# A change to a kernel

A Trainium2 kernel in raw Bass. Each change is traced through the code before it is run; then its result is given, and at the end why.

## The inputs

From the reference program:

~~~python
kernel_name = 'mk_decoder_preln_d2_seqx_r8_05be36'
~~~

The reference program's inputs, by name, type and shape:

~~~text
x: float32 [16, 64, 256]
ctx_1024: float32 [16, 64, 128]
mask_BxS2_bf1: bool [16, 64]
L0_attn_W_in: float32 [1280, 256]
L0_attn_W_dt: float32 [512, 128]
L0_attn_b_dt: float32 [512]
L0_attn_conv_w: float32 [512, 1, 4]
L0_attn_conv_b: float32 [512]
L0_attn_A_log: float32 [512, 16]
L0_attn_D_param: float32 [512]
L0_attn_W_out: float32 [256, 512]
L0_xattn_Wq: float32 [256, 2048]
L0_xattn_Wk: float32 [128, 2048]
L0_xattn_Wv: float32 [128, 2048]
L0_xattn_Wo: float32 [2048, 256]
L0_xattn_gq: float32 [128]
L0_xattn_gk: float32 [128]
L0_ffn_w_router: float32 [2, 256]
L0_ffn_w_fc: float32 [2, 1024, 256]
L0_ffn_w_proj: float32 [2, 256, 1024]
L1_attn_Wqkv: float32 [768, 256]
L1_attn_b_qkv: float32 [768]
L1_attn_Wout: float32 [256, 256]
L1_attn_b_out: float32 [256]
L1_xattn_Wq: float32 [256, 2048]
L1_xattn_Wk: float32 [128, 1024]
L1_xattn_Wv: float32 [128, 1024]
L1_xattn_Wo: float32 [2048, 256]
L1_ffn_w_gate: float32 [1024, 256]
L1_ffn_w_up: float32 [1024, 256]
L1_ffn_w_down: float32 [256, 1024]
~~~

## The kernel

This version passes the check below. Parts that the changes do not touch are left out, as marked.

~~~python
from contextlib import ExitStack
import concourse.bass as bass
from concourse import mybir
F32 = mybir.dt.float32
BF16 = mybir.dt.bfloat16
U8 = mybir.dt.uint8
ALU = mybir.AluOpType
ACT = mybir.ActivationFunctionType
AX = mybir.AxisListType
B, S, D = 16, 64, 256
TOK = B * S
NT = TOK // 128
KH = D // 128
HALF = TOK // 2
EPS = 1e-5
DI, DXB, DST, DCONV, DTR = 512, 64, 16, 4, 128
NK = DI // 128
CD, HD, NH = 128, 128, 16
NKV = 8
HID = 1024
HB = HID // 128
HDS = D // NH
# ... lines 23 to 25 left out
NEG = -1e30
# ... lines 27 to 30 left out
        self.sem, self.n = sem, 0
# ... lines 32 to 41 left out
def program(nc, io, out):
    ctx = ExitStack()
    with ctx:
        def sb(name, shape, dt=F32):
            return ctx.enter_context(nc.sbuf_tensor(name, shape, dt))
        sems = {}
        def sem(name):
            if name not in sems:
                sems[name] = ctx.enter_context(nc.semaphore(name))
            return sems[name]
        ident = sb("ident", [128, 128])
# ... lines 53 to 57 left out
        xnT = sb("xnT", [128, KH, TOK])
# ... lines 59 to 63 left out
        small = sb("small", [128, 160])
# ... lines 65 to 69 left out
        ps = ctx.enter_context(nc.psum_tensor("ps", [128, 8, 512], F32))
        region = {"A": sb("region_a", [128, 48 * 256]), "B": sb("region_b", [128, 48 * 256]),
                  "C": sb("region_c", [128, 64 * 256]), "D": sb("region_d", [128, 4 * 256])}
        m_rows = [nc.dram_tensor(f"m_rows{k}", (128, TOK), F32).ap() for k in range(NK)]
        def view(name, kb, shape, dt=F32, rows=128):
            size = 4 if dt == F32 else 2 if dt == BF16 else 1
            n = 1
            for d in shape:
                n *= d
            a = int(kb * 256)
            words = n * size // 4
            v = region[name][0:rows, a:a + words]
            if dt != F32:
                v = v.bitcast(dt)
            if len(shape) == 2:
                v = v.rearrange("p (a b) -> p a b", b=shape[1])
            if len(shape) == 3:
                v = v.rearrange("p (a b c) -> p a b c", b=shape[1], c=shape[2])
            return v
# ... lines 89 to 124 left out
        q_rows = view("B", 41, [HALF])
        wqk = view("C", 16, [NH, KH, CD])
        mask_add = view("C", 32, [B // 2, S])
        mask_f = view("C", 36, [B // 2, S])
        q_T = view("C", 40, [4, HALF])
        sm_t = view("C", 48, [B, S])
        sm_e = view("C", 52, [B, S])
        mask_u8 = view("C", 60, [B, S], U8)
        o_T = view("C", 56, [4, HALF])
# ... lines 134 to 142 stand in the diff
        a_bias = view("A", 40, [NH, S])
        a_bv = view("A", 44, [D])
        a_bo = view("A", 45, [D])
# ... lines 146 to 159 stand in the diff
        t_up_q = t_wq[1].rearrange("p (k n) -> p k n", k=KH)
        t_down_q = t_wq[2].rearrange("p (k n) -> p k n", k=HB)
        t_xr = view("C", 16, [NT, D])
        t_xq = view("C", 24, [NT, D], BF16)
        t_xqT = view("C", 28, [KH, TOK], BF16)
        t_h = [view("C", 32 + 4 * i, [HID]) for i in range(2)]
        t_gate = [view("C", 40 + 4 * i, [HID]) for i in range(2)]
        t_hq = [view("C", 48 + 2 * i, [HID], BF16) for i in range(2)]
        t_r = [view("C", 56 + 4 * i, [HID]) for i in range(2)]
        t_hqT = [view("C", 2 * i, [HB, 128], BF16) for i in range(2)]
        magic_col, unmagic_col = small[:, 40:41], small[:, 41:42]
        def tiles2(a):
            return ps[:, a, :].rearrange("p (t n) -> p t n", t=2)
        def pair(a):
            return ps[:, a:a + 2, :].rearrange("p a n -> p (a n)")
# ... lines 175 to 211 left out
        def _(sp):
            def load(dst, src, name):
                sp.dma_start(dst, src).then_inc(sem(name), 16)
# ... lines 215 to 260 left out
            sp.wait_ge(sem("ln_xn"), 2 * NT)
            for name, dst in (("f_router", f_router), ("f_fc", f_fc), ("f_proj", f_proj)):
                load(dst, io[name], "ld_f")
            sp.wait_ge(sem("ln_xn"), 3 * NT)
# ... lines 265 to 272 left out
            sp.wait_ge(sem("f_h"), 4 * HB)
            for i, name in enumerate(("t_gate", "t_up")):
                load(t_w[i], io[name], "ld_t")
            sp.wait_ge(sem("f_pr"), 4 * HB)
# ... lines 277 to 280 left out
            sp.wait_ge(sem("st_out"), 16 * NT)
        @block.gpsimd
        def _(pool):
            step = Counted(sem("pool_step"))
# ... lines 285 to 287 left out
            def softplus_poly(k):
                pool.wait_ge(sem("m_pa"), k)
                pool.tensor_tensor(m_poly, m_poly, m_e, ALU.add).then_inc(sem("m_pb"), 1)
# ... lines 291 to 314 left out
                    if n == 12:
                        softplus_sum(k + 1)
            pool.wait_ge(sem("ld_a"), 80)
            pool.wait_ge(sem("ln_xn"), 4 * NT)
            pool.tensor_tensor(x[:, :, :], x[:, :, :], a_bo.unsqueeze(1).to_broadcast([128, NT, D]), ALU.add)\
# ... lines 320 to 325 stand in the diff
                    step.on(pool.tensor_scalar(w, w, small[:, 19 + i:20 + i], 1.0, ALU.mult, ALU.min))
                    pool.wait_ge(step.sem, step.n)
                    step.on(pool.tensor_scalar(w, w, -1.0, MAGIC, ALU.max, ALU.add))
                    pool.wait_ge(step.sem, step.n)
                    pool.tensor_scalar(t_wq[i][:, HALF * c:HALF * c + HALF], w, MAGIC, None, ALU.subtract)\
                        .then_inc(sem("t_wq"), 1)
        @block.scalar
        def _(act):
            step = Counted(sem("act_step"))
            def after(ins):
                step.on(ins)
                act.wait_ge(step.sem, step.n)
            def ln_rstd(ln, g):
                act.wait_ge(sem("ln_var"), 4 * ln + g + 1)
                r = rstd[:, 2 * g:2 * g + 2]
                after(act.activation(r, mv[:, 2 * g:2 * g + 2, 1], ACT.Ln, bias=eps_col))
# ... lines 342 to 348 stand in the diff
                for g in range(4):
                    ln_turned(ln, g)
            def exp_tables():
                act.preload_act_table_set("natural_log_exp_and_others")
            exp_tables()
            act.wait_ge(sem("ready"), 1)
            norm_rows(0)
            act.wait_ge(sem("ld_par"), 32)
            act.activation(a_log[:, :, :], a_log[:, :, :], ACT.Exp).then_inc(sem("m_aexp"), 1)
# ... lines 358 to 360 left out
            def part0(src, rows):
                act.activation(m_part[0][0:rows], src[0:rows], ACT.Copy).then_inc(sem("m_p0"), 1)
            def part1(rows):
                act.wait_ge(sem("m_r1"), 1)
                act.activation(m_part[1][0:rows], m_rest[0:rows], ACT.Copy).then_inc(sem("m_p1"), 1)
            def c_rows(k):
                src = done("C", k)
                if k >= 1:
                    act.wait_ge(sem("st_rows"), 16 * k)
                act.activation(m_rowsT, src, ACT.Copy).then_inc(sem("m_cT"), 1)
            def step_in(k):
                src = done("dt", k)
# ... lines 373 to 376 left out
                act.activation(m_e, src, ACT.Abs, bias=mpar[:, k, 7:8]).then_inc(sem("m_ax"), 1)
            def step_exp(k):
                act.wait_ge(sem("m_ax"), k + 1)
                act.activation(m_e, m_e, ACT.Exp, scale=-1.0).then_inc(sem("m_ex"), 1)
# ... lines 381 to 388 left out
            def lags(q, parts=range(DCONV)):
                src = done("x", q).rearrange("p (b t) -> p b t", t=S)
                if q:
                    act.wait_ge(sem("m_conv"), 1)
                for lag in parts:
                    rows = slice(32 * lag, 32 * lag + 32)
# ... lines 395 to 403 left out
            act.activation(m_dtl, pair(0), ACT.Copy).then_inc(sem("m_dtl"), 1)
# ... lines 405 to 448 left out
            def cross(layer, beside):
                turns, tag = TURNS[layer], f"x{layer}"
                filled, freed = sem(tag + "_filled"), sem(tag + "_free_act")
                def bank(job):
                    w = turns[job][0]
                    act.wait_ge(filled, w + 1)
                    return ps[:, 6 + w % 2, :]
                def folded(i):
                    b = bank(("wvo", i, 0))
                    act.activation(wvo[:, 2 * i:2 * i + 2, :].rearrange("p a n -> p (a n)"), b,
                                   ACT.Copy).then_inc(freed, 1)
# ... lines 460 to 469 stand in the diff
                def queries(it, a):
                    b = bank(("q", it, a))
                    if layer == 0:
                        act.activation(q_sq[:, a, :], b, ACT.Square)
                        act.activation(q_T[:, a, :], b, ACT.Copy, scale=g_col).then_inc(freed, 1)
                    else:
                        act.activation(q_T[:, a, :], b, ACT.Copy).then_inc(freed, 1)
                def keys(it, a):
                    b = bank(("k", it, a))
                    act.activation(k_sq[:, a, :], b, ACT.Square)
                    act.activation(k_T[:, a, :], b, ACT.Copy).then_inc(freed, 1)
                def key_norms(it):
                    for c in range(2):
# ... lines 483 to 488 left out
                        act.activation(rn, rn, ACT.Exp, scale=-0.5).then_inc(sem("x0_rk"), 1)
                    act.activation(q_rows, bank(("qr", it, 0)), ACT.Copy).then_inc(freed, 1)
                def query_norms(it):
# ... lines 492 to 497 left out
                    act.activation(small[:, 112:128], lnq, ACT.Exp, scale=-0.5).then_inc(sem("x0_rq"), 1)
# ... lines 499 to 525 left out
            def hidden_squared(n):
                act.wait_ge(sem("f_leaky"), n + 1)
                if n >= 4:
                    act.wait_ge(sem("f_pr"), n - 3)
                act.activation(f_act[n % 4], f_leaky[n % 2], ACT.Square).then_inc(sem("f_act"), 1)
            def route_exp(half):
                cs = slice(4 * half, 4 * half + 4)
                act.wait_ge(sem("f_ld"), half + 1)
# ... lines 534 to 559 left out
            ln_rstd(2, 2)
            ln_rstd(2, 3)
            for n in range(3, 6):
                hidden_squared(n)
            ln_turned(2, 2)
            ln_turned(2, 3)
            for n in range(6, 4 * HB):
# ... lines 567 to 578 stand in the diff
                else:
                    act.activation(a_qh[0][:, half, cs], src, ACT.Identity, scale=parity[:, 0:1],
# ... lines 581 to 606 stand in the diff
                after(act.activation(r, mv[:, 2 * g:2 * g + 2, 1], ACT.Ln, bias=eps_col))
                act.activation(r, r, ACT.Exp, scale=-0.5).then_inc(sem("ln_rstd"), 1)
            def rounded_rows(g):
                act.wait_ge(sem("t_xs"), g)
                for t in (2 * g, 2 * g + 1):
                    last = act.activation(t_xr[:, t, :], xn[:, t, :], ACT.Identity, scale=small[:, 32 + t:33 + t],
# ... lines 613 to 628 left out
            for s in range(NT + 4):
# ... lines 630 to 655 left out
                if s >= 4:
# ... lines 657 to 660 left out
                    act.activation(t_hqT[t % 2], ps[:, 4 + 3 * (t % 2), :].bitcast(BF16)
                                   .rearrange("p (k n) -> p k n", k=HB), ACT.Copy).then_inc(sem("t_hT"), 1)
        @block.tensor
        def _(pe):
            def ln_turn(ln, g):
# ... lines 666 to 672 stand in the diff
                for g in range(4):
                    ln_turn(ln, g)
                pe.wait_ge(sem("ln_T"), 4 * ln + 4)
            pe.wait_ge(sem("ld_ident"), 16)
            norm_rows(0)
            pe.wait_ge(sem("ld_win"), 32)
            def project(pair_at, lhs, rows=128, rhs=None, halves=KH, cs=(0, 1)):
                for c in cs:
# ... lines 681 to 724 left out
            def out_rows(t, k):
                at = tiles2(6 + t // 2 if t < 4 else t // 2)[:, t % 2, :]
# ... lines 727 to 784 left out
            def cross(layer, beside):
# ... lines 786 to 788 left out
                def bank(job):
# ... lines 790 to 793 left out
                    return ps[:, 6 + w % 2, :]
                filled = sem(tag + "_filled")
                wv_h, wo_h = (wvT, wo) if layer == 0 else (wvT1, wo1)
                def fold(i):
                    b = bank(("wvo", i, 0))
                    for a in range(2):
                        h = 2 * i + a
                        last = pe.matmul(b[:, 256 * a:256 * a + 256], wv_h[:, h if layer == 0 else h // 2, :],
# ... lines 802 to 809 stand in the diff
                            for k in range(KH):
                                c = (2 * a + k) * 128
                                last = pe.matmul(b[:, c:c + 128], wqT1[:, 2 * i + a, 128 * k:128 * k + 128],
                                                 wkT1[:, i, :], start=True, stop=True)
                        last.then_inc(filled, 1)
                def cols(it):
                    return slice(it // 4 * HALF, it // 4 * HALF + HALF)
# ... lines 817 to 849 left out
                def scores(it):
# ... lines 851 to 853 left out
                    elif layer == 1:
                        pe.wait_ge(sem("t_ws"), 1)
# ... lines 856 to 867 left out
                def turn_probs(it):
                    pe.wait_ge(sem(tag + "_p"), it + 1)
                    for c in range(2):
                        b = bank(("pT", it, c))
                        for m in range(4):
                            at = 8 * c + 2 * m
# ... lines 874 to 931 left out
            def route(half):
                if half:
                    pe.wait_ge(sem("f_x"), 1)
                else:
                    pe.wait_ge(sem("ld_f"), 48)
                pe.wait_ge(sem("ln_T"), 4 * 2 + 2 * half + 2)
                for t in range(4):
                    for k in range(KH):
                        at = HALF * half + 128 * t
                        last = pe.matmul(ps[:, 0, 2 * t:2 * t + 2], xnT[:, k, at:at + 128], f_router[:, k, :],
                                         start=(k == 0), stop=(k == KH - 1))
                last.then_inc(sem("f_logit"), 1)
            def hidden(n):
                c, e, hb = n // (2 * HB), n // HB % 2, n % HB
                if n < 2:
                    pe.wait_ge(sem("x0_raw"), 8)
                    pe.wait_ge(sem("x0_c_free"), 14)
                elif n < 4:
                    pe.wait_ge(sem("x0_free_act"), TURNS[0][("o", 7, 3)][2])
                else:
                    pe.wait_ge(sem("f_leaky"), n - 3)
                if n == 2 * HB:
                    pe.wait_ge(sem("ln_T"), 4 * 2 + 4)
                for k in range(KH):
                    last = pe.matmul(ps[:, 4 + n % 4, :], f_fc[:, k, HID * e + 128 * hb:HID * e + 128 * hb + 128],
                                     xnT[:, k, c * HALF:c * HALF + HALF], start=(k == 0), stop=(k == KH - 1))
                last.then_inc(sem("f_h"), 1)
            def expert_out(n):
                e, hb = n // HB % 2, n % HB
                pe.wait_ge(sem("f_act"), n + 1)
                if n % (2 * HB) == 0:
# ... lines 963 to 968 stand in the diff
                    last = pe.matmul(tiles2(2 * e + t // 2)[:, t % 2, :], f_act[n % 4][:, 128 * t:128 * t + 128],
                                     f_proj[:, HB * e + hb, :], start=(hb == 0 and t % 2 == 0),
                                     stop=(hb == HB - 1), skip_group_check=True)
                last.then_inc(sem("f_pr"), 1)
            def beside_x0(it, at):
                if (it, at) == (0, "head 1"):
                    ln_turn(1, 2)
                    ln_turn(1, 3)
                if (it, at) == (4, "begin"):
                    pe.wait_ge(sem("ln_T"), 4 * 1 + 4)
# ... lines 979 to 981 left out
                if (it, at) == (7, "head 1"):
                    route(0)
                if (it, at) == (8, "turn"):
                    hidden(0)
                if (it, at) == (8, "context"):
                    hidden(1)
                if (it, at) == (9, "begin"):
                    expert_out(0)
                    hidden(2)
            pe.wait_ge(sem("ld_const"), 80)
# ... lines 992 to 1089 stand in the diff
                for k in range(KH):
                    for a in range(2):
                        last = pe.transpose(xt[:, k, 128 * a:128 * a + 128],
                                            t_xq[:, 2 * g + a, 128 * k:128 * k + 128], identb[:, :])
                last.then_inc(sem("t_xtr"), 1)
            def widen(t, w, at, name):
                for c in range(2):
                    for k in range(KH):
# ... lines 1098 to 1101 left out
            pe.wait_ge(sem("t_wq"), 12)
# ... lines 1103 to 1140 left out
        def _(dve):
            step = Counted(sem("dve_step"))
            def after(ins):
                step.on(ins)
                dve.wait_ge(step.sem, step.n)
            def ln_add(ln, g, ready=None):
                if ready is not None:
                    dve.wait_ge(ready, g + 1)
                    src = tiles2(6 + g) if ln == 1 and g < 2 else tiles2(g)
                    after(dve.tensor_tensor(x[:, 2 * g:2 * g + 2, :], src, x[:, 2 * g:2 * g + 2, :], ALU.add))
                for t in (2 * g, 2 * g + 1):
                    last = dve.bn_stats(stats[:, t, :], x[:, t, :])
                after(last)
                for t in (2 * g, 2 * g + 1):
                    last = dve.bn_aggr(mv[:, t, :], stats[:, t, :])
                last.then_inc(sem("ln_var"), 1)
            def ln_scale(ln, g):
                dve.wait_ge(sem("ln_rstd"), 4 * ln + g + 1)
                for t in (2 * g, 2 * g + 1):
                    dve.tensor_scalar(xn[:, t, :], x[:, t, :], mv[:, t, 0:1], rstd[:, t:t + 1],
                                      ALU.subtract, ALU.mult).then_inc(sem("ln_xn"), 1)
            def norm_rows(ln, ready=None):
                for g in range(4):
                    if ln == 0:
                        dve.wait_ge(sem(f"ld_rows{g}"), 16)
                    ln_add(ln, g, ready)
                    if g >= 1:
                        ln_scale(ln, g - 1)
                ln_scale(ln, 3)
# ... lines 1170 to 1196 left out
            def first_step():
# ... lines 1198 to 1202 left out
                dve.tensor_copy(m_rowsT, pair(proj_pair("C", 0))).then_inc(sem("m_cT"), 1)
# ... lines 1204 to 1213 left out
            def skip(k):
                dve.wait_ge(sem("m_y"), DST * (k + 1))
                dve.scalar_tensor_tensor(out=m_u[:, k, :], in0=m_u[:, k, :], scalar=mpar[:, k, 5:6], in1=pair(4),
                                         op0=ALU.mult, op1=ALU.add).then_inc(sem("m_yd"), 1)
# ... lines 1218 to 1220 left out
            for u in range(NK * DST):
# ... lines 1222 to 1230 left out
                dve.tensor_tensor(pair(2), pair(0), m_du, ALU.mult).then_inc(sem("m_dbu"), 1)
# ... lines 1232 to 1235 left out
                dve.tensor_tensor_scan(m_h[u % 3], m_da[u % 3].rearrange("p b t -> p (b t)"), pair(2), 0.0,
                                       ALU.mult, ALU.add).then_inc(sem("m_scan"), 1)
# ... lines 1238 to 1242 left out
            cs = [slice(c * HALF, c * HALF + HALF) for c in range(2)]
# ... lines 1244 to 1256 left out
            def cross(layer, beside):
# ... lines 1258 to 1310 left out
            def route(half):
                c = slice(4 * half, 4 * half + 4)
                dve.wait_ge(sem("f_logit"), half + 1)
                after(dve.tensor_copy(dlt[:, c], lg[:, :, 0]))
                dve.tensor_tensor(dlt[:, c], dlt[:, c], lg[:, :, 1], ALU.subtract).then_inc(sem("f_diff"), 1)
                dve.wait_ge(sem("f_diff"), half + 1)
                after(dve.tensor_scalar(mag[:, c], dlt[:, c], -1.0, None, ALU.mult))
                dve.tensor_tensor(mag[:, c], mag[:, c], dlt[:, c], ALU.max).then_inc(sem("f_ld"), 1)
                after(dve.tensor_scalar(pick[:, c], dlt[:, c], 0.0, None, ALU.is_ge))
            def route_weights(half):
                c = slice(4 * half, 4 * half + 4)
                dve.wait_ge(sem("f_e"), half + 1)
# ... lines 1323 to 1326 left out
            def leaky(n):
# ... lines 1328 to 1330 left out
                if n >= 2:
                    dve.wait_ge(sem("f_act"), n - 1)
                dve.tensor_tensor(f_leaky[n % 2], h, f_neg[n % 2], ALU.add).then_inc(sem("f_leaky"), 1)
            def add_expert(done):
                c, e = (done - 1) // 2, (done - 1) % 2
                dve.wait_ge(sem("f_pr"), HB * done)
# ... lines 1337 to 1341 left out
                last.then_inc(sem("f_x"), 1)
                dve.wait_ge(sem("f_x"), done)
            def beside_x0(it, at):
                if (it, at) == (5, "end"):
                    ln_add(2, 0, sem("x0_out"))
                    ln_add(2, 1, sem("x0_out"))
# ... lines 1348 to 1354 left out
            ln_add(1, 0, sem("m_out"))
            ln_add(1, 1, sem("m_out"))
# ... lines 1357 to 1361 left out
            last.then_inc(sem("a_qb"), 1)
            after(dve.tensor_tensor(g_col, gq_col, gk_col, ALU.mult))
            dve.tensor_scalar(g_col, g_col, QSCALE, None, ALU.mult).then_inc(sem("x0_g"), 1)
            ln_add(1, 2, sem("m_out"))
            ln_add(1, 3, sem("m_out"))
# ... lines 1367 to 1371 left out
            ln_add(2, 2, sem("x0_out"))
            ln_add(2, 3, sem("x0_out"))
            route_weights(0)
            leaky(3)
            ln_scale(2, 2)
            ln_scale(2, 3)
            for n in range(4, 4 * HB):
                leaky(n)
                if n == 14:
                    route(1)
                if n == 17:
# ... lines 1383 to 1434 stand in the diff
                by_batch = mask_u8[rows].rearrange("p (j r) k -> p r j k", r=2)[:, r]
                last = dve.tensor_copy(mask_f[rows], by_batch)
# ... lines 1437 to 1445 stand in the diff
            def added_rows(g):
                dve.wait_ge(sem("x1_out"), g + 1)
                after(dve.tensor_tensor(x[:, 2 * g:2 * g + 2, :], tiles2(g), x[:, 2 * g:2 * g + 2, :], ALU.add))
                for t in (2 * g, 2 * g + 1):
                    last = dve.bn_stats(stats[:, t, :], x[:, t, :])
# ... lines 1451 to 1454 left out
            def scaled_rows(g):
                c = slice(2 * g, 2 * g + 2)
                dve.wait_ge(sem("ln_rstd"), 4 * 5 + g + 1)
# ... lines 1458 to 1468 left out
            def row_scales(g):
                c = slice(2 * g, 2 * g + 2)
                dve.tensor_scalar(g_sc[:, c], xs[:, c], ws[:, 0:1], None, ALU.mult)
                dve.tensor_scalar(u_sc[:, c], xs[:, c], ws[:, 1:2], None, ALU.mult).then_inc(sem("t_sc"), 1)
# ... lines 1473 to 1490 left out
            for s in range(NT + 4):
# ... lines 1492 to 1496 left out
                if s < NT:
# ... lines 1498 to 1508 left out
                    dve.reciprocal(hr[:, c], hs[:, c]).then_inc(sem("t_hr"), 1)
# ... lines 1510 to 1515 left out
                if s >= 4:
                    t = s - 4
                    dve.wait_ge(sem("t_dn"), t + 1)
                    dve.scalar_tensor_tensor(out=x[:, t, :], in0=ps[:, 5 + t % 2, 0:D],
                                             scalar=dn[:, t:t + 1], in1=x[:, t, :],
                                             op0=ALU.mult, op1=ALU.add).then_inc(sem("y_done"), 1)
def layouts(i):
# ... lines 1523 to 1554 left out
    a_bias = np.where(causal, (slope[:, None] * pos[None, :])[None], NEG)
# ... lines 1556 to 1597 left out
~~~

## The check

Each version is built for the chip and then run in the instruction-level simulator with its race detector on. The run must end, and the outputs must be finite and agree with the reference within bounds. A version can fail by a data race, a semaphore race, a deadlock, NaN or inf, wrong values, a read of memory that it has not written, or a refusal by the build. The simulator fills memory that was never written with NaN and refuses most reads of bytes that still belong to an earlier tile. The race detector takes semaphore waits and drains, with what follows from them, as order. Queue order serves between TensorE's matmuls and transposes, except in the row-tile case below; on another engine it does not order a compute instruction's write after an earlier compute instruction's read, whatever the distance. It also counts as data races, when nothing orders them, two engines on one PSUM bank and 32-partition quadrant, reads included; two matmuls from different row tiles of one tiling mode into one bank and quadrant; and two Pool instructions in which different Q7 cores both read or both write the same 16 partitions, the cores being counted from each operand's start partition. A wait on an engine's compute instruction covers its earlier compute instructions. Most reads of SBUF or PSUM bytes last written under another tensor's name are refused, padding included.

## Change 1, to the kernel above

~~~diff
--- before.py
+++ after.py
@@ -134,9 +134,9 @@
         p_T = view("B", 44, [4, 256])
         f_fc = view("B", 0, [KH, 2 * HID])
         f_proj = view("B", 16, [2 * HB, D])
-        f_neg = [view("C", 16 + 2 * i, [HALF]) for i in range(2)]
-        f_leaky = [view("C", 20 + 2 * i, [HALF]) for i in range(2)]
-        f_act = [view("C", 24 + 2 * i, [HALF]) for i in range(4)]
+        f_neg = [view("C", 32 + 2 * i, [HALF]) for i in range(2)]
+        f_leaky = [view("C", 36 + 2 * i, [HALF]) for i in range(2)]
+        f_act = [view("C", 40 + 2 * i, [HALF]) for i in range(4)]
         f_router = view("B", 40, [KH, 2])
         a_wqkv = view("B", 32, [KH, 3 * D])
         a_wout = view("B", 38, [KH, D])
@@ -146,14 +146,17 @@
         a_qh = [view("C", 8 * i, [KH, TOK]) for i in range(2)]
         a_k = view("C", 16, [KH, TOK])
         a_v = view("C", 24, [NT, D])
-        a_t = [view("C", 32 + 4 * i, [2, NT, S]) for i in range(2)]
-        a_e = [view("C", 40 + 4 * i, [2, NT, S]) for i in range(2)]
-        a_pT = [view("C", 48 + 4 * i, [2, 4, 128]) for i in range(2)]
-        a_top = view("C", 56, [2, NT])
+        a_t = [view("C", 32 + 4 * i, [4, 4, S]) for i in range(2)]
+        a_e = [view("C", 40 + 4 * i, [4, 4, S]) for i in range(2)]
+        a_pT = [view("C", 48 + 4 * i, [4, 2, 128]) for i in range(2)]
+        a_top = view("C", 56, [4, 4])
         a_den = view("C", 57, [NT, NH])
-        a_o = view("C", 0, [NT, D])
-        a_oT = view("C", 8, [KH, TOK])
-        a_pairs = [(g, e, 8 * (g // 2) + 4 * (g % 2) + e) for g in range(4) for e in range(2)]
+        a_o = view("B", 24, [NT, D])
+        a_oT = view("D", 0, [KH, HALF])
+        def a_heads(i):
+            return slice(4 * (i % 4), 4 * (i % 4) + 4)
+        def ln_bank(ln, g):
+            return tiles2(2 + g % 2 if ln == 3 else g)
         t_w = [view("B", 8 * i, [2048]) for i in range(3)]
         t_wq = [view("B", kb, [2048], BF16) for kb in (24, 28, 40)]
         t_gate_q = t_wq[0].rearrange("p (k n) -> p k n", k=KH)
@@ -320,6 +323,7 @@
                 .then_inc(sem("a_bo"), 1)
             pool.wait_ge(sem("t_ws"), 1)
             pool.wait_ge(sem("x1_mask"), 1)
+            pool.wait_ge(sem("a_otr"), 4)
             for i in range(3):
                 for c in range(4):
                     w = t_w[i][:, HALF * c:HALF * c + HALF]
@@ -342,7 +346,7 @@
                 act.activation(r, r, ACT.Exp, scale=-0.5).then_inc(sem("ln_rstd"), 1)
             def ln_turned(ln, g):
                 act.wait_ge(sem("ln_tr"), 4 * ln + g + 1)
-                act.activation(xnT[:, :, 256 * g:256 * g + 256], tiles2(g), ACT.Copy).then_inc(sem("ln_T"), 1)
+                act.activation(xnT[:, :, 256 * g:256 * g + 256], ln_bank(ln, g), ACT.Copy).then_inc(sem("ln_T"), 1)
             def norm_rows(ln):
                 for g in range(4):
                     ln_rstd(ln, g)
@@ -460,10 +464,12 @@
                 if layer == 1:
                     for i in range(NH // 2):
                         folded(i)
+                        beside(-1, f"fold {i}")
                     for i in range(NH // 2):
                         b = bank(("wqk", i, 0))
                         act.activation(wqk[:, 2 * i:2 * i + 2].rearrange("p a b c -> p (a b c)"), b,
                                        ACT.Copy).then_inc(freed, 1)
+                        beside(-1, f"wqk {i}")
                 def exps(it):
                     act.wait_ge(sem(tag + "_shift"), it + 1)
                     act.activation(sm_e, sm_t, ACT.Exp).then_inc(sem(tag + "_exp"), 1)
@@ -567,12 +573,16 @@
                 hidden_squared(n)
                 if n == 2 * HB:
                     route_exp(1)
-            norm_rows(3)
-            act.wait_ge(sem("a_qb"), 1)
-            for n in range(8):
-                half, is_k, c = n // 4, n // 2 % 2, n % 2
+                if n == 21:
+                    ln_rstd(3, 0)
+                    ln_rstd(3, 1)
+                if n == 23:
+                    ln_turned(3, 0)
+                    ln_turned(3, 1)
+            def projected(n):
+                c, half, is_k = n // 4, n // 2 % 2, n % 2
                 act.wait_ge(sem("a_proj"), n + 1)
-                src, cs = ps[:, 4 + n % 4, :], slice(c * HALF, c * HALF + HALF)
+                src, cs = ps[:, 4 + n if n < 4 else 6 + n % 2, :], slice(c * HALF, c * HALF + HALF)
                 if is_k:
                     act.activation(a_k[:, half, cs], src, ACT.Identity, bias=qkb[:, 2 + half:3 + half])\
                         .then_inc(sem("a_qk"), 1)
@@ -581,26 +591,65 @@
                                    bias=qb_half[:, 0, half:half + 1])
                     act.activation(a_qh[1][:, half, cs], src, ACT.Identity, scale=parity[:, 1:2],
                                    bias=qb_half[:, 1, half:half + 1]).then_inc(sem("a_qk"), 1)
-            for i in range(NH // 2 + 1):
-                if i < NH // 2:
-                    act.wait_ge(sem("a_shift"), i + 1)
-                    if i >= 2:
-                        act.wait_ge(sem("a_tr"), 2 * (i - 1))
-                        act.wait_ge(sem("a_den"), i - 1)
-                    act.activation(a_e[i % 2], a_t[i % 2], ACT.Exp).then_inc(sem("a_exp"), 1)
-                if i >= 1:
-                    if i >= 3:
-                        act.wait_ge(sem("a_ctx"), i - 2)
-                    for a in range(2):
-                        act.wait_ge(sem("a_tr"), 2 * (i - 1) + a + 1)
-                        act.activation(a_pT[(i - 1) % 2][:, a], ps[:, 6 + a, :].rearrange("p (a b) -> p a b", a=4),
-                                       ACT.Copy).then_inc(sem("a_pT"), 1)
-            for g in range(4):
-                act.wait_ge(sem("a_otr"), g + 1)
-                act.activation(a_oT[:, :, 256 * g:256 * g + 256], tiles2(4 + g), ACT.Copy)\
-                    .then_inc(sem("a_oT"), 1)
-            norm_rows(4)
-            cross(1, lambda it, at: None)
+            def a_exps(i):
+                act.wait_ge(sem("a_shift"), i + 1)
+                if i >= 2:
+                    act.wait_ge(sem("a_tr"), 2 * (i - 1))
+                    act.wait_ge(sem("a_den"), i - 1)
+                act.activation(a_e[i % 2], a_t[i % 2], ACT.Exp).then_inc(sem("a_exp"), 1)
+            def a_turned(i):
+                if i >= 2:
+                    act.wait_ge(sem("a_ctx"), i - 1)
+                for c in range(2):
+                    act.wait_ge(sem("a_tr"), 2 * i + c + 1)
+                    act.activation(a_pT[i % 2][:, 2 * c:2 * c + 2].rearrange("p a b c -> p (a b c)"), ps[:, 6 + c, :],
+                                   ACT.Copy).then_inc(sem("a_pT"), 1)
+            def a_rows_turned(half):
+                for g in range(2):
+                    act.wait_ge(sem("a_otr"), 2 * half + g + 1)
+                    act.activation(a_oT[:, :, 256 * g:256 * g + 256], tiles2(2 * half + g), ACT.Copy)\
+                        .then_inc(sem("a_oT"), 1)
+            def weight_sum(i):
+                act.wait_ge(sem("ld_t"), 48)
+                if i:
+                    act.wait_ge(sem("t_abs"), i)
+                act.activation(t_wq[2], t_w[i], ACT.Abs, accum_out=small[:, 13 + i:14 + i]).then_inc(sem("t_abs"), 1)
+            act.wait_ge(sem("a_qb"), 1)
+            for n in range(4):
+                projected(n)
+            ln_rstd(3, 2)
+            ln_rstd(3, 3)
+            ln_turned(3, 2)
+            ln_turned(3, 3)
+            projected(4)
+            projected(5)
+            a_exps(0)
+            projected(6)
+            projected(7)
+            a_exps(1)
+            a_turned(0)
+            for i in range(2, 8 + 1):
+                if i < 8:
+                    a_exps(i)
+                a_turned(i - 1)
+                if 2 <= i <= 4:
+                    weight_sum(i - 2)
+                if i == 6:
+                    a_rows_turned(0)
+            ln_rstd(4, 0)
+            ln_rstd(4, 1)
+            ln_turned(4, 0)
+            ln_turned(4, 1)
+            def beside_x1(it, at):
+                if (it, at) == (-1, "fold 3"):
+                    a_rows_turned(1)
+                if (it, at) == (-1, "wqk 3"):
+                    ln_rstd(4, 2)
+                    ln_rstd(4, 3)
+                if (it, at) == (0, "head 1"):
+                    ln_turned(4, 2)
+                    ln_turned(4, 3)
+            cross(1, beside_x1)
             def last_rstd(g):
                 act.wait_ge(sem("ln_var"), 4 * 5 + g + 1)
                 r = rstd[:, 2 * g:2 * g + 2]
@@ -666,7 +715,7 @@
                 pe.wait_ge(sem("ln_xn"), 8 * ln + 2 * g + 2)
                 for k in range(KH):
                     for a in range(2):
-                        last = pe.transpose(tiles2(g)[:, k, 128 * a:128 * a + 128],
+                        last = pe.transpose(ln_bank(ln, g)[:, k, 128 * a:128 * a + 128],
                                             xn[:, 2 * g + a, 128 * k:128 * k + 128], ident[:, :])
                 last.then_inc(sem("ln_tr"), 1)
             def norm_rows(ln):
@@ -802,8 +851,10 @@
                                          wo_h[:, h, :], start=True, stop=True)
                     last.then_inc(filled, 1)
                 if layer == 1:
+                    pe.wait_ge(sem("a_pT"), 16)
                     for i in range(NH // 2):
                         fold(i)
+                        beside(-1, f"fold {i}")
                     for i in range(NH // 2):
                         b = bank(("wqk", i, 0))
                         for a in range(2):
@@ -963,6 +1014,8 @@
                     pe.wait_ge(sem("f_diff"), n // (2 * HB) + 1)
                 if n == HB:
                     pe.wait_ge(sem("ln_T"), 4 * 2 + 4)
+                if n == 3 * HB:
+                    pe.wait_ge(sem("ln_T"), 4 * 3 + 2)
                 if n >= 2 * HB and hb == 0:
                     pe.wait_ge(sem("f_x"), n // HB - 1)
                 for t in range(4):
@@ -992,98 +1045,150 @@
             pe.wait_ge(sem("ld_xqk"), 192)
             pe.wait_ge(sem("ln_T"), 4 * 1 + 2)
             cross(0, beside_x0)
-            for n in range(3, 4 * HB + 2):
-                if n == 13:
-                    route(1)
-                if n < 4 * HB:
-                    hidden(n)
-                expert_out(n - 2)
-                if n == 6:
-                    ln_turn(2, 2)
-                    ln_turn(2, 3)
-            norm_rows(3)
-            pe.wait_ge(sem("ld_a"), 80)
-            for n in range(8):
-                half, is_k, c = n // 4, n // 2 % 2, n % 2
-                if n >= 4:
-                    pe.wait_ge(sem("a_qk"), n - 3)
+            def a_project(n):
+                c, half, is_k = n // 4, n // 2 % 2, n % 2
+                if n < 4:
+                    pe.wait_ge(sem("f_leaky"), 4 * HB - 3 + n)
+                elif n < 6:
+                    pe.wait_ge(sem("a_qk"), n - 1)
+                else:
+                    pe.wait_ge(sem("a_qk"), n - 1)
                 col = 128 * (2 * is_k + half)
                 for k in range(KH):
-                    last = pe.matmul(ps[:, 4 + n % 4, :], a_wqkv[:, k, col:col + 128],
+                    last = pe.matmul(ps[:, 4 + n if n < 4 else 6 + n % 2, :], a_wqkv[:, k, col:col + 128],
                                      xnT[:, k, HALF * c:HALF * c + HALF], start=(k == 0), stop=(k == KH - 1))
                 last.then_inc(sem("a_proj"), 1)
-            for j in range(4):
-                for s in range(2):
-                    for r in range(2):
-                        b = 4 * j + 2 * r + s
-                        for k in range(KH):
-                            last = pe.matmul(tiles2(j)[64 * r:64 * r + 64, s, :], xnT[:, k, S * b:S * b + S],
-                                             a_wqkv[:, k, 2 * D:3 * D], start=(k == 0), stop=(k == KH - 1))
-                last.then_inc(sem("a_vproj"), 1)
+            def a_values(half):
+                for j in (2 * half, 2 * half + 1):
+                    for s in range(2):
+                        for r in range(2):
+                            b = 4 * j + 2 * r + s
+                            for k in range(KH):
+                                last = pe.matmul(tiles2(j)[64 * r:64 * r + 64, s, :], xnT[:, k, S * b:S * b + S],
+                                                 a_wqkv[:, k, 2 * D:3 * D], start=(k == 0), stop=(k == KH - 1))
+                    last.then_inc(sem("a_vproj"), 1)
             def a_scores(i):
-                g, e, _ = a_pairs[i]
-                pe.wait_ge(sem("a_qk"), 8)
-                if i >= 1:
+                half, g = i // 4, i % 4
+                if i == 0:
+                    pe.wait_ge(sem("a_qk"), 4)
+                else:
                     pe.wait_ge(sem("a_t"), i)
-                for j in range(NT):
+                if i == 4:
+                    pe.wait_ge(sem("a_qk"), 8)
+                for j in range(4):
                     for s in range(2):
-                        b = 2 * j + s
-                        for a in range(2):
-                            rows = slice(64 * (g % 2) + 32 * a, 64 * (g % 2) + 32 * a + 32)
-                            last = pe.matmul(ps[64 * s:64 * s + 64, 4 + a, S * j:S * j + S],
-                                             a_qh[e][rows, g // 2, S * b:S * b + S],
-                                             a_k[rows, g // 2, S * b:S * b + S], start=True, stop=True)
+                        b = 8 * half + 2 * j + s
+                        for e in range(2):
+                            for a in range(2):
+                                rows, c = slice(64 * (g % 2) + 32 * a, 64 * (g % 2) + 32 * a + 32), 256 * e + S * j
+                                last = pe.matmul(ps[64 * s:64 * s + 64, 4 + a, c:c + S],
+                                                 a_qh[e][rows, g // 2, S * b:S * b + S],
+                                                 a_k[rows, g // 2, S * b:S * b + S], start=True, stop=True)
                 last.then_inc(sem("a_s"), 1)
             def a_turn(i):
                 pe.wait_ge(sem("a_exp"), i + 1)
                 if i >= 1:
                     pe.wait_ge(sem("a_pT"), 2 * i)
-                for a in range(2):
-                    for j in range(4):
-                        last = pe.transpose(ps[:, 6 + a, 128 * j:128 * j + 128],
-                                            a_e[i % 2][:, a, 2 * j:2 * j + 2, :].rearrange("p a b -> p (a b)"),
-                                            ident[:, :])
+                for c in range(2):
+                    for a in range(2):
+                        for j in range(2):
+                            at = 256 * a + 128 * j
+                            last = pe.transpose(ps[:, 6 + c, at:at + 128],
+                                                a_e[i % 2][:, 2 * c + a, 2 * j:2 * j + 2, :]
+                                                .rearrange("p a b -> p (a b)"), ident[:, :])
                     last.then_inc(sem("a_tr"), 1)
             def a_context(i):
-                h0 = a_pairs[i][2]
+                half, h0 = i // 4, a_heads(i).start
                 pe.wait_ge(sem("a_pT"), 2 * i + 2)
-                pe.wait_ge(sem("a_v"), 4)
-                for a in range(2):
-                    c = HDS * (h0 + 2 * a)
-                    for j in range(4):
+                pe.wait_ge(sem("a_v"), 2 * half + 2)
+                for a in range(4):
+                    c = HDS * (h0 + a)
+                    for j in range(2):
                         for s in range(2):
                             for r in range(2):
-                                last = pe.matmul(ps[64 * s:64 * s + 64, 2 * r + j // 2,
-                                                    256 * (j % 2) + c:256 * (j % 2) + c + HDS],
+                                last = pe.matmul(ps[64 * s:64 * s + 64, 2 * half + r, 256 * j + c:256 * j + c + HDS],
                                                  a_pT[i % 2][64 * r:64 * r + 64, a, j, 64 * s:64 * s + 64],
-                                                 a_v[64 * r:64 * r + 64, 2 * j + s, c:c + HDS],
+                                                 a_v[64 * r:64 * r + 64, 4 * half + 2 * j + s, c:c + HDS],
                                                  start=True, stop=True)
                 last.then_inc(sem("a_ctx"), 1)
-            for i in range(NH // 2 + 2):
-                if i < NH // 2:
+            def a_turn_rows(half):
+                pe.wait_ge(sem("a_o"), 2 * half + 2)
+                for g in (2 * half, 2 * half + 1):
+                    for k in range(KH):
+                        for a in range(2):
+                            last = pe.transpose(tiles2(g)[:, k, 128 * a:128 * a + 128],
+                                                a_o[:, 2 * g + a, 128 * k:128 * k + 128], ident[:, :])
+                    last.then_inc(sem("a_otr"), 1)
+            def a_out(half):
+                for g in (2 * half, 2 * half + 1):
+                    pe.wait_ge(sem("a_oT"), g + 1)
+                    for t in range(2):
+                        at = 256 * (g % 2) + 128 * t
+                        for k in range(KH):
+                            last = pe.matmul(tiles2(g)[:, t, :], a_oT[:, k, at:at + 128], a_wout[:, k, :],
+                                             start=(k == 0), stop=(k == KH - 1))
+                    last.then_inc(sem("a_out"), 1)
+            for n in range(3, 4 * HB):
+                if n == 13:
+                    route(1)
+                if n == 24:
+                    ln_turn(3, 0)
+                    ln_turn(3, 1)
+                hidden(n)
+                expert_out(n - 2)
+                if n == 6:
+                    ln_turn(2, 2)
+                    ln_turn(2, 3)
+            pe.wait_ge(sem("ld_a"), 80)
+            pe.wait_ge(sem("ln_T"), 4 * 3 + 2)
+            a_project(0)
+            expert_out(4 * HB - 2)
+            a_project(1)
+            expert_out(4 * HB - 1)
+            a_project(2)
+            a_project(3)
+            pe.wait_ge(sem("f_x"), 3)
+            a_values(0)
+            a_scores(0)
+            ln_turn(3, 2)
+            ln_turn(3, 3)
+            pe.wait_ge(sem("ln_T"), 4 * 3 + 4)
+            a_project(4)
+            a_project(5)
+            a_project(6)
+            a_scores(1)
+            a_project(7)
+            a_values(1)
+            pe.wait_ge(sem("a_qk"), 8)
+            a_turn(0)
+            for i in range(2, 8 + 2):
+                if i < 8:
                     a_scores(i)
-                if i >= 2:
-                    a_context(i - 2)
-                if 1 <= i <= NH // 2:
+                a_context(i - 2)
+                if i <= 8:
                     a_turn(i - 1)
-            for g in range(4):
-                pe.wait_ge(sem("a_o"), 4)
-                for k in range(KH):
-                    for a in range(2):
-                        last = pe.transpose(tiles2(4 + g)[:, k, 128 * a:128 * a + 128],
-                                            a_o[:, 2 * g + a, 128 * k:128 * k + 128], ident[:, :])
-                last.then_inc(sem("a_otr"), 1)
-            for t in range(NT):
-                pe.wait_ge(sem("a_oT"), t // 2 + 1)
-                for k in range(KH):
-                    last = pe.matmul(tiles2(t // 2)[:, t % 2, :], a_oT[:, k, 128 * t:128 * t + 128], a_wout[:, k, :],
-                                     start=(k == 0), stop=(k == KH - 1))
-                if t % 2:
-                    last.then_inc(sem("a_out"), 1)
-            norm_rows(4)
+                if i == 6:
+                    a_turn_rows(0)
+                if i == 7:
+                    a_out(0)
+            ln_turn(4, 0)
+            ln_turn(4, 1)
+            def beside_x1(it, at):
+                if (it, at) == (-1, "fold 3"):
+                    a_turn_rows(1)
+                if (it, at) == (-1, "fold 7"):
+                    a_out(1)
+                if (it, at) == (0, "begin"):
+                    pe.wait_ge(sem("ln_T"), 4 * 4 + 2)
+                if (it, at) == (0, "head 1"):
+                    ln_turn(4, 2)
+                    ln_turn(4, 3)
+                if (it, at) == (4, "begin"):
+                    pe.wait_ge(sem("ln_T"), 4 * 4 + 4)
             pe.wait_ge(sem("t_abs"), 3)
+            pe.wait_ge(sem("a_t"), 8)
             pe.matmul(ps[:, 4, 0:3], ones[:, :], small[:, 13:16], start=True, stop=True).then_inc(sem("t_sum"), 1)
-            cross(1, lambda it, at: None)
+            cross(1, beside_x1)
             def turn_rows(g):
                 pe.wait_ge(sem("t_xq"), g + 1)
                 xt = ps[:, 4 + g, 0:256].bitcast(BF16).rearrange("p (k n) -> p k n", k=KH)
@@ -1383,52 +1488,74 @@
                     route_weights(1)
                 if n % HB == 3 and n > 3:
                     add_expert(n // HB)
+                if n == 20:
+                    ln_add(3, 0)
+                    ln_add(3, 1)
+                if n == 22:
+                    ln_scale(3, 0)
+                    ln_scale(3, 1)
             add_expert(4)
-            norm_rows(3)
-            dve.wait_ge(sem("ld_t"), 48)
-            for i in range(3):
-                dve.tensor_reduce(small[:, 13 + i:14 + i], t_w[i], AX.X, ALU.add, apply_absolute_value=True)\
-                    .then_inc(sem("t_abs"), 1)
-            dve.wait_ge(sem("ld_a"), 80)
-            for j in range(4):
-                dve.wait_ge(sem("a_vproj"), j + 1)
-                dve.tensor_tensor(a_v[:, 2 * j:2 * j + 2, :], tiles2(j),
-                                  a_bv.unsqueeze(1).to_broadcast([128, 2, D]), ALU.add).then_inc(sem("a_v"), 1)
-            def a_sums(i):
-                h0 = a_pairs[i][2]
-                dve.wait_ge(sem("a_exp"), i + 1)
-                dve.tensor_reduce(a_den.rearrange("p j h -> p h j")[:, h0:h0 + 3:2], a_e[i % 2], AX.X, ALU.add)\
-                    .then_inc(sem("a_den"), 1)
-            for i in range(NH // 2):
-                h0 = a_pairs[i][2]
+            def a_values(half):
+                for j in (2 * half, 2 * half + 1):
+                    dve.wait_ge(sem("a_vproj"), j + 1)
+                    dve.tensor_tensor(a_v[:, 2 * j:2 * j + 2, :], tiles2(j),
+                                      a_bv.unsqueeze(1).to_broadcast([128, 2, D]), ALU.add).then_inc(sem("a_v"), 1)
+            def a_shifts(i):
                 t = a_t[i % 2]
                 dve.wait_ge(sem("a_s"), i + 1)
                 if i >= 2:
                     dve.wait_ge(sem("a_exp"), i - 1)
-                dve.tensor_tensor(t, pair(4).rearrange("p (a b k) -> p a b k", a=2, k=S),
-                                  a_bias[:, h0:h0 + 3:2, :].unsqueeze(2).to_broadcast([128, 2, NT, S]),
+                dve.tensor_tensor(t, pair(4).rearrange("p (a b k) -> p a b k", a=4, k=S),
+                                  a_bias[:, a_heads(i), :].unsqueeze(2).to_broadcast([128, 4, 4, S]),
                                   ALU.add).then_inc(sem("a_t"), 1)
                 dve.wait_ge(sem("a_t"), i + 1)
                 after(dve.tensor_reduce(a_top, t, AX.X, ALU.max))
-                dve.tensor_tensor(t, t, a_top.unsqueeze(3).to_broadcast([128, 2, NT, S]),
+                dve.tensor_tensor(t, t, a_top.unsqueeze(3).to_broadcast([128, 4, 4, S]),
                                   ALU.subtract).then_inc(sem("a_shift"), 1)
-                if i >= 1:
-                    a_sums(i - 1)
-            a_sums(NH // 2 - 1)
-            dve.wait_ge(sem("a_den"), NH // 2)
-            after(dve.reciprocal(a_den, a_den))
-            for g in range(4):
-                r, j0 = g // 2, 2 * (g % 2)
-                dve.wait_ge(sem("a_ctx"), NH // 2)
-                for j in range(2):
-                    last = dve.tensor_tensor(
-                        a_o[:, 2 * (j0 + j) + r, :].rearrange("p (h d) -> p h d", d=HDS),
-                        tiles2(g)[:, j, :].rearrange("p (h d) -> p h d", d=HDS),
-                        a_den[:, 2 * (j0 + j) + r, :].unsqueeze(2).to_broadcast([128, NH, HDS]), ALU.mult)
-                last.then_inc(sem("a_o"), 1)
+            def a_sums(i):
+                half = i // 4
+                dve.wait_ge(sem("a_exp"), i + 1)
+                dve.tensor_reduce(a_den.rearrange("p j h -> p h j")[:, a_heads(i), 4 * half:4 * half + 4], a_e[i % 2],
+                                  AX.X, ALU.add).then_inc(sem("a_den"), 1)
+            def a_divide(half):
+                js = slice(4 * half, 4 * half + 4)
+                dve.wait_ge(sem("a_den"), 4 * half + 4)
+                after(dve.reciprocal(a_den[:, js, :], a_den[:, js, :]))
+                dve.wait_ge(sem("a_ctx"), 4 * half + 4)
+                for r in range(2):
+                    for j in range(2):
+                        t = 4 * half + 2 * j + r
+                        last = dve.tensor_tensor(
+                            a_o[:, t, :].rearrange("p (h d) -> p h d", d=HDS),
+                            tiles2(2 * half + r)[:, j, :].rearrange("p (h d) -> p h d", d=HDS),
+                            a_den[:, t, :].unsqueeze(2).to_broadcast([128, NH, HDS]), ALU.mult)
+                    last.then_inc(sem("a_o"), 1)
+            ln_add(3, 2)
+            ln_add(3, 3)
+            dve.wait_ge(sem("ld_a"), 80)
+            a_values(0)
+            ln_scale(3, 2)
+            ln_scale(3, 3)
+            a_shifts(0)
+            a_shifts(1)
+            a_sums(0)
+            a_values(1)
+            for i in range(2, 8):
+                a_shifts(i)
+                a_sums(i - 1)
+                if i == 5:
+                    a_divide(0)
             dve.wait_ge(sem("a_bo"), 1)
-            norm_rows(4, sem("a_out"))
+            ln_add(4, 0, sem("a_out"))
+            ln_add(4, 1, sem("a_out"))
+            a_sums(7)
+            ln_scale(4, 0)
+            ln_scale(4, 1)
+            a_divide(1)
             ws, iws = small[:, 16:19], small[:, 19:22]
+            dve.wait_ge(sem("t_sum"), 1)
+            after(dve.tensor_scalar(ws, ps[:, 4, 0:3], 1.0 / (HID * D), EPS, ALU.mult, ALU.add))
+            dve.reciprocal(iws, ws).then_inc(sem("t_ws"), 1)
             dve.wait_ge(sem("ld_x1m"), 16)
             for r in range(2):
                 rows = slice(64 * r, 64 * r + 64)
@@ -1437,9 +1564,10 @@
             after(last)
             dve.tensor_scalar(mask_add, mask_f, 1.0, -NEG, ALU.subtract, ALU.mult).then_inc(sem("x1_mask"), 1)
             dve.wait_ge(sem("x1_mask"), 1)
-            dve.wait_ge(sem("t_sum"), 1)
-            after(dve.tensor_scalar(ws, ps[:, 4, 0:3], 1.0 / (HID * D), EPS, ALU.mult, ALU.add))
-            dve.reciprocal(iws, ws).then_inc(sem("t_ws"), 1)
+            ln_add(4, 2, sem("a_out"))
+            ln_add(4, 3, sem("a_out"))
+            ln_scale(4, 2)
+            ln_scale(4, 3)
             cross(1, lambda it, at: None)
             xs, xrs = small[:, 24:32], small[:, 32:40]
             g_sc, u_sc = small[:, 56:64], small[:, 64:72]
~~~

### Trace

1. Hunks in order.
- Views: f_neg, f_leaky and f_act move to C 32-48. a_t, a_e and a_pT are reshaped, a_o moves to B 24-32 and a_oT to D 0-4. `ln_bank` is new.
- Pool adds `wait_ge(sem("a_otr"), 4)`.
- ACT: `ln_bank` in `ln_turned`, new beside calls, ln 3 rows inside the FFN loop, projection in new order (banks 4-7, then 6-7), attention in token halves, `weight_sum` with accum_out, ln 4 rows inside cross(1).
- PE: the same reordering, new waits on a_pT 16, ln_T 14 and a_t 8.
- DVE: ln 3 adds at n = 20 and 22, half-wise values and divide, t_ws before the mask.

2. Do the moved FFN buffers hit layer 0 data? q_T is C 40-48, mask_add C 32-34, mask_f C 36-38. `hidden(0)` waits x0_raw 8, and f_leaky and f_act follow f_h. The scores of turn 7 are therefore taken before f_neg or f_act is written. sm_t (48) and o_T (56) lie outside. The body raising x0_raw is left out.

3. Reuse of C 32-48 by attention. a_t[0] covers f_neg: `a_project(3)` waits f_leaky 32, and a_s 1 comes later on PE. a_t[1] covers f_leaky, read by ACT before f_act 32, which `expert_out(31)` waits for before `a_scores(0)`. a_e covers f_act: its last reader, expert_out(31), also precedes a_s 1. a_k and a_v (C 16-32) no longer touch FFN data. Sound.

4. Early ln 3. add_expert(2) runs at n=19, so x tiles 0-3 are final at n=20. ACT raises ln_rstd 13 and 14 after n=21, and DVE scales at n=22. PE at n=24 waits ln_xn 26 and 28, and transposes into banks 2 and 3. Are those banks free? The e=1 sums of experts 8-15 were read by add_expert(2), before ln_xn 26. expert_out(22) and (23) use banks 0-1; expert_out(24) returns to bank 2 after `wait_ge(sem("ln_T"), 4 * 3 + 2)`. xnT columns 0-511 were last read by hidden(15). No wait cycle: ln_scale at DVE n=22 needs f_h 23, which PE issues before its n=24 work.

5. Projection banks. n=0..3 wait f_leaky 29..32 for banks 4..7. n=4 (bank 6) waits a_qk 3, n=5 (bank 7) a_qk 4, n=6 a_qk 5, n=7 a_qk 6; each matches the evacuation of that bank. a_scores(0) needs banks 4-5 and all first-half q and k: a_qk 4 covers both. i=4 waits a_qk 8. a_turn(0) follows a_qk 8, so banks 6-7 are empty. a_values(0) writes banks 0-1 after f_x 3. a_values(1) writes banks 2-3 after ln_T 16.

6. Indices. Scores put batch 8·half+2j+s on rows 64s, bank 4+a, column 256e+64j; the view `a=4` gives head 4g+2a+e, matching `a_heads`. The transpose of tiles 2j, 2j+1 gives partition 64r+key for batch 8·half+4j+2r+s. a_v tile 4·half+2j+s at rows 64r holds batch 4(2·half+j)+2r+s, the same. Output bank 2·half+r, column 256j, is token tile 4·half+2j+r, which a_divide uses. a_den slices agree.

7. Row tiles. In a_scores bank 4+a sees only rows 64(g%2)+32a within one i, and the next i waits a_t. In a_context, row tile r writes only bank 2·half+r. No two row tiles meet in a bank without a wait.

8. Attention loop by hand. i=2: scores(2) needs a_t 2, context(0) a_pT 2, turn(1) a_exp 2; ACT exps(2) needs a_shift 3, a_tr 2, a_den 1. All come from work already issued. i=5: DVE divides after a_ctx 4, which PE gives at its i=5 (context 3). i=6: PE waits a_o 2, ACT then copies a_oT. i=7: a_out(0), with a_oT 1 and 2 issued by ACT at i=6. The last context(7) needs a_pT 16, given by ACT at i=8. DVE's `ln_add(4, 0, sem("a_out"))` before a_sums(7) blocks nothing: a_exps(7) needs a_shift 8 and a_den 6, already issued. a_pT slot reuse waits a_ctx i-1, correct. Does the next a_shifts overwrite a_top while the subtraction reads it? Its wait on the new a_t add covers the earlier DVE work.

9. Second half inside cross(1). PE waits a_pT 16 before the folds take banks 6-7. After fold 3 a_turn_rows(1) needs a_o 4, from a_divide(1), which precedes DVE's t_sum wait. ACT's a_rows_turned(1) overwrites D after a_otr 3, later on PE than a_out(0). a_out(1) after fold 7 waits a_oT 3 and 4, so banks 2-3 are read. DVE ln_add(4,2) follows; ACT rstd comes after wqk 3, and PE turns at head 1. No cycle is visible. The homes of wvo and D's other tenants are left out.
For xnT, ACT's ln_turned(4,0..1) precedes its first fold copy, so even bank waits carry the order, beside the explicit ln_T 18. Second-half columns wait ln_T 20 at turn 4.

10. weight_sum writes scratch t_wq[2], B 40-44, legal BF16 SBUF; f_router and q_rows there are finished. `ld_t` 48 covers the loads. The Trainium skill's activation-table page says the accumulator adds fp32 results, so the bf16 scratch does not round the sum. Each scratch rewrite waits t_abs i. PE reads small 13:16 after t_abs 3, and writes bank 4 after a_t 8, once DVE has read it. Scores in layer 1 wait t_ws, covering DVE's read of bank 4.

11. a_o in B 24-32 follows f_proj (expert_out 31 is done by a_ctx). Pool's t_wq[0] and [1] overwrite it only after a_otr 4. wqk (C 16-32) is copied after PE finished context(7). mask_add and mask_f overwrite a_t after a_sums(7) waited a_exp 8. a_oT is 2·512 words, exactly D's 1024.

12. No fault was found. The riskiest new access is the ln 3 transpose into banks 2-3 between expert groups, closed by ln_xn 26/28 before it and ln_T 14 after it. The remaining risk is in left-out tenants of B, C and D. The forecast is a pass.

Verdict before the run: it passes the check (chance of passing: 82 in 100).

### Result

The version passed the check. It also gave the right result on a Trainium2 chip.

## Why change 1 passed

A near version failed with a data race:

~~~text
RaceCondition: Single-core race (core 0)
WRITE(region_b) without proper synchronization with prior op READ(region_b) which is PE instruction #2034, but this WRITE is only synchronized with PE instructions through #2025.
Prior Instruction I-4485 :  PE Matmult wait:S[a_o]>=4 out=[dt.float32@ps_set+1024:[[4096, 128], [1, 128]]] in=[dt.float32@ident_set:[[128, 128], [1, 128]], dt.float32@region_b_set+7168:[[12288, 128], [1, 128]]] start_tensor_calc=True stop_tensor_calc=True is_transpose=True tile_size=(128, 128) tile_position=(0, 0) 
[cut]
~~~

From that version to this one:

~~~diff
--- before.py
+++ after.py
@@ -324,4 +324,5 @@
             pool.wait_ge(sem("t_ws"), 1)
             pool.wait_ge(sem("x1_mask"), 1)
+            pool.wait_ge(sem("a_otr"), 4)
             for i in range(3):
                 for c in range(4):
~~~

The place most easily broken is region B 24-32, where `a_o` now sits under `t_wq[0]` and `t_wq[1]` (B 24 and 28). Its second half is transposed late: `a_turn_rows(1)` runs inside cross(1) at `"fold 3"`. Pool's older waits do not reach that point. `t_ws` follows `t_sum`, whose matmul PE issues before `cross(1, beside_x1)`; `x1_mask` adds only DVE work that waits on nothing later from PE. The added `pool.wait_ge(sem("a_otr"), 4)` is met only by the last transpose group.

The near version differs by that line alone. Its message names a PE transpose waiting `S[a_o]>=4` and reading `region_b_set+7168`. 7168 is 28·256, so this is `a_o` tile 4, the first read of `a_turn_rows(1)`. The racing write is not shown in the excerpt. It is likely Pool's `tensor_scalar` into `t_wq[1]`, which starts at B 28. The message's rule decides the case: a write needs a wait that covers the prior PE read, and synchronization reached only #2025, not #2034.

The trace in hindsight. The forecast was right. Step 11 holds the deciding reason: Pool's `t_wq[0]` and `[1]` "overwrite it only after a_otr 4". Step 12 ranks the ln 3 transpose as riskiest, though the near run failed at step 11's place. No step's argument is false; only step 1's list is loose, since at n = 22 DVE runs `ln_scale`, not `ln_add`, as step 4 says. Steps 2 and 9 rested partly on left-out lines: the body raising `x0_raw`, and the homes of `wvo` and region D's other tenants. The pass settles those doubts for the checker, and the chip run gave the right result.

To carry over. When a buffer moves onto memory that another engine later overwrites, and its last reads move later in the program, check that the overwriter is ordered behind the last of those reads, for example by a wait on a semaphore raised by that read or by a later compute instruction of the same engine. Waits on semaphores raised earlier in the reader's stream do not cover them.
